# A change to a kernel

A Trainium2 kernel in raw Bass. Each change is traced through the code before it is run; then its result is given, and at the end why.

## The inputs

From the reference program:

~~~python
kernel_name = 'mk_perceiver_d1_seqx_r2_258c3a'
~~~

The reference program's inputs, by name, type and shape:

~~~text
x: float32 [16, 64, 512]
ctx_1024: float32 [16, 1601, 512]
mask_BxSxS2_ik1: int32 [16, 64, 1601]
L0_xattn_gamma: float32 [512]
L0_xattn_beta: float32 [512]
L0_attn_W_qkv: float32 [1536, 512]
L0_attn_W_out: float32 [512, 512]
L0_ffn_router_w: float32 [8, 512]
L0_ffn_expert_w1: float32 [8, 2048, 512]
L0_ffn_expert_w2: float32 [8, 512, 2048]
~~~

## The kernel

This version passes the check below. Parts that the changes do not touch are left out, as marked.

~~~python
from contextlib import ExitStack
import concourse.bass as bass
from concourse import mybir
ALU = mybir.AluOpType
ACT = mybir.ActivationFunctionType
AX = mybir.AxisListType
F32 = mybir.dt.float32
F32R = mybir.dt.float32r
I32 = mybir.dt.int32
P = 128
BATCH, SEQ, D = 16, 64, 512
T = 1601
TILES = BATCH * SEQ // P
KC = D // P
BLK = 512
CHUNKS = -(-T // P)
T_REST = T - (CHUNKS - 1) * P
NBLK = -(-T // BLK)
EXPERTS, FFN = 8, 2048
FB = FFN // BLK
FC = FFN // P
WB, WBLK = 2 * FB, KC * BLK
# ... lines 23 to 25 left out
ROOM = TOKENS // P + 1
PLACES = EXPERTS * ROOM
ROW = 16
WIDTHS = (288, 320, 288, 272, 256, 248, 240, 240)
MORE = 15
WIDEST = max(WIDTHS)
KINDS = WIDTHS + (P,)
LAG = 2
RING = 4
UP_BANKS = 3
TURN = 7
# ... lines 37 to 43 left out
C_ID, C_TRI, C_ONE, C_ME, C_SPARE, C_EXP = 0, P, 2 * P, 3 * P, 3 * P + 1, 3 * P + 2
# ... lines 45 to 50 left out
RESTS = 3
LAST = TILES - 1
def fill_order():
    for which in ("wq", "wk", "m"):
        for n in range(KC):
            yield which, 0, n
    for kind in ("xq", "rest0", "rest1", "qr"):
        yield kind, 0, 0
    for which in ("wv", "vo"):
        for n in range(KC):
            yield which, 0, n
    for kind in ("xq", "rest0", "rest1"):
        yield kind, 1, 0
    for r in range(1, TILES):
        for n in range(NBLK):
            yield "p", r - 1, n
        for kind, t in (("logit", r - 3), ("xn", r - 2), ("qr", r), ("rank", r - 3), ("g", r - 2), ("s", r - 2),
                        ("u", r - 2), ("pt", r - 2), ("out", r - 2), ("xq", r + 1), ("rest0", r + 1),
                        ("rest1", r + 1), ("xr", r - 2)):
            if 0 <= t < TILES:
# ... lines 71 to 80 stand in the diff
def by_act(kind, t, n):
    if kind == "xn":
# ... lines 83 to 85 left out
def filled_at(kind, t, n=0):
    return FILL[kind, t, n] + 1
def copied_at(kind, t, n=0):
    i = FILL[kind, t, n]
    return ACTS[i], ACTS[:i + 1].count(ACTS[i])
def bank_at(kind, t, n=0):
    return NBLK + FILL[kind, t, n] % BANKS
def bank_before(kind, t, n=0):
    i = FILL[kind, t, n]
    return copied_at(*FILLS[i - BANKS]) if i >= BANKS else None
def scored_at(j, blk):
    return j * (NBLK - 1) + blk + 1
def summed_at(j, blk):
    return j * NBLK + PV_ORDER.index(blk) + 1
class Steps:
    def __init__(self, engine, semaphore):
        self.engine, self.semaphore, self.before, self.n = engine, semaphore, 0, 0
# ... lines 103 to 106 left out
    def enter(self, turn, per_turn):
        self.start = self.before + self.n
        self.before, self.n, self.per_turn = turn * per_turn + self.start, 0, per_turn
    def leave(self, turns):
        assert self.n == self.per_turn, self.n
        self.before, self.n = self.start + turns * self.per_turn, 0
def tiles_in(width):
# ... lines 114 to 119 stand in the diff
PER_TURNED_TILE = [len(tiles_in(width)) * int(width > 2 * P) for width in KINDS]
class Window:
    def __init__(self, kind, turn=None):
        self.kind, self.turn, self.width = kind, turn, KINDS[kind]
        self.tiles = tiles_in(self.width)
        self.turned = self.width > 2 * P
        self.par, self.ring = kind % 2, kind % 3
    def at(self, per_window, k=0):
        base = sum(per_window[:self.kind]) + k
        return base if self.turn is None else self.turn * per_window[self.kind] + base
STATIC = [Window(kind) for kind in range(EXPERTS)]
def block_due(w, c):
    if c % 2:
        return None
    if c < 8:
        return w, 4 + c // 2
# ... lines 136 to 141 stand in the diff
    same = [v for v in STATIC[:w.kind] if not v.turned and (w.turned or v.par == w.par)]
    return same[-1].at(PER_TILE, len(same[-1].tiles)) if same else 0
def build(nc, x, ctx_in, ctx_turned, mask, gamma, beta, w_qkv, w_out, w_router, w1, w2, consts, acc):
    tokens_x = nc.dram_tensor("tokens_x", (TOKENS + P, D), F32, kind="Internal").ap()
    slots_m = nc.dram_tensor("slots_m", (PLACES * P, ROW), F32, kind="Internal").ap()
    with ExitStack() as stack:
        def sb(name, shape, dt=F32):
            return stack.enter_context(nc.sbuf_tensor(name, shape, dt))
        def sem(name):
            return stack.enter_context(nc.semaphore(name))
# ... lines 152 to 154 left out
        route = sb("route", [P, 1400])
        zeros = sb("zeros", [P, D])
# ... lines 157 to 164 stand in the diff
        yT = sb("yT", [P, KC, WIDEST])
# ... lines 166 to 174 stand in the diff
        hid = sb("hid", [P, 2, WIDEST])
        sb("arena_end", [P, 392])
        def view(at, *dims):
            n = 1
            for d in dims:
                n *= d
            a = arena[:, at:at + n]
            if len(dims) == 2:
                a = a.rearrange("p (a b) -> p a b", a=dims[0])
            if len(dims) == 3:
                a = a.rearrange("p (a b c) -> p a b c", a=dims[0], b=dims[1])
            return a
        ident = cst[:, C_ID:C_ID + P]
# ... lines 188 to 197 left out
        xn = arena[:, 4096:4608]
        xnT = view(4608, KC, P)
        gT = view(5120, KC, P)
        uu = arena[:, 5632:6144]
        xr = [arena[:, 6144 + i * D:6144 + (i + 1) * D] for i in range(2)]
        xrT = view(7168, KC, P)
# ... lines 204 to 207 left out
        bound = arena[:, 9793:9793 + T]
        prob = arena[:, 11394:11394 + T]
# ... lines 210 to 215 stand in the diff
        probT = view(37888, CHUNKS, P)
        xqT = view(39552, KC, P)
# ... lines 218 to 222 left out
        rest = [view(42632 + i * 2 * D, 2, D) for i in range(RESTS)]
        yb = [yb_space[:, i * D:(i + 1) * D] for i in range(2)]
        xg = [rows_space[:, t, :] for t in range(3)]
        xT_parts = [[xT[:, par, part, :].rearrange("p (k t) -> p k t", k=KC) for part in range(2)] for par in range(2)]
# ... lines 227 to 231 left out
        var, half = small[:, 9:10], small[:, 18:19]
# ... lines 233 to 236 left out
        at = [0]
        def rt(*dims):
            n = dims[0] * (dims[1] if len(dims) == 2 else 1)
            a = route[:, at[0]:at[0] + n]
            at[0] += n
            return a.rearrange("p (a b) -> p a b", a=dims[0]) if len(dims) == 2 else a
        logit, logit2, tmp, rank = rt(EXPERTS), rt(EXPERTS), rt(EXPERTS), rt(EXPERTS)
# ... lines 244 to 248 left out
        best, low, posf, token = rt(TOP_K), rt(1), rt(TOP_K), rt(1)
        ratio = [rt(1) for _ in range(2)]
# ... lines 251 to 257 stand in the diff
        order_f, count_p, over, lots, base = (rt(EXPERTS) for _ in range(5))
        step_order, step_base, ends = rt(EXPERTS), rt(EXPERTS), rt(EXPERTS + 1)
# ... lines 260 to 264 left out
        more_e, more_at = rt(MORE).bitcast(I32), rt(MORE).bitcast(I32)
        assert at[0] <= 1400
        ps = stack.enter_context(nc.psum_tensor("ps", [P, 8 * BLK], F32))
        def bank(i, n=1):
            return ps[:, i * BLK:(i + n) * BLK]
        x_in, x1_in, x_rest_in, cst_in, gb_in = sem("x_in"), sem("x1_in"), sem("x_rest_in"), sem("cst_in"), sem("gb_in")
        wq_in, wk_in, wv_in, wo_in, rw_in = sem("wq_in"), sem("wk_in"), sem("wv_in"), sem("wo_in"), sem("rw_in")
        ctx_here = [sem(f"ctx_here{b}") for b in range(NBLK - 1)]
        ctxT_here = [sem(f"ctxT_here{b}") for b in range(NBLK - 1)]
        rest_here = [sem(f"rest_here{i}") for i in range(RESTS)]
        mask_in = sem("mask_in")
        v_own, p_own = sem("v_own"), sem("p_own")
        xq_ready = sem("xq_ready")
        filled = sem("filled")
        copied = {True: sem("copied_by_act"), False: sem("copied_by_dve")}
        scored = sem("scored")
# ... lines 281 to 284 left out
        pv_block = sem("pv_block")
# ... lines 286 to 300 left out
        order_ready, more_ready = sem("order_ready"), sem("more_ready")
        row_steps = sem("row_steps")
        m_here = sem("m_here")
        x_here = [sem(f"x_here{t}") for t in range(3)]
        raw_here = [sem(f"raw_here{j}") for j in range(WB)]
        w_high_ready, w_ready = sem("w_high_ready"), sem("w_ready")
        x_turned, x_high_ready, x_ready = sem("x_turned"), sem("x_high_ready"), sem("x_ready")
        up_done, gelu_done = sem("up_done"), sem("gelu_done")
        h_high_ready, h_ready = sem("h_high_ready"), sem("h_ready")
# ... lines 310 to 316 stand in the diff
        def load_block(eng, e, j):
            w, n = (w2, j // 2) if j % 2 else (w1, j // 2)
            eng.dma_start(w_raw[j], w[bass.ds(e, 1), :, n * WBLK:(n + 1) * WBLK].rearrange("o p n -> p (o n)")
                          ).then_inc(raw_here[j], 16)
        def wait_past(eng, semaphore, value):
            if not isinstance(value, int) or value > 0:
                eng.wait_ge(semaphore, value)
        def tile_of(j):
            return res[:, j * D:(j + 1) * D]
        def runs(j):
            return 0 <= j < TILES
        def carry_waits(dve):
            dve.memset(small[:, 20:21], 0.0)
        def carry_pool_waits(pool, own, column=22):
# ... lines 331 to 335 left out
        def wait_copied(eng, kind, t, n=0):
            act, count = copied_at(kind, t, n)
            eng.wait_ge(copied[act], count)
# ... lines 339 to 348 stand in the diff
                if p >= RESTS:
                    sp.wait_ge(pv_block, summed_at(p - RESTS, NBLK - 1))
                for b in range(2):
                    sp.dma_start(rest[p % RESTS][0:T_REST, b, :], ctx_in[2 * p + b, (CHUNKS - 1) * P:T, :]
                                 ).then_inc(rest_here[p % RESTS], 16)
            def load_turned(p, blk):
                if p >= 1:
                    sp.wait_ge(scored, scored_at(p - 1, blk))
# ... lines 357 to 363 left out
            def store_sum(t):
                act, count = copied_at("out", t)
                sp.wait_ge(copied[act], count)
                sp.dma_start(acc[t * P:(t + 1) * P, :], tile_of(t)).then_inc(acc_set, 16)
# ... lines 368 to 385 left out
            sp.dma_start(slots_m.rearrange("(p s) d -> p s d", p=P), nobody).then_inc(zero_out, 16)
            sp.dma_start(tokens_x[TOKENS:TOKENS + P, :], zeros[:]).then_inc(zero_out, 16)
            sp.dma_start(acc[TOKENS:TOKENS + P, :], zeros[:]).then_inc(acc_set, 16)
# ... lines 389 to 397 left out
            for r in range(1, TILES):
                if runs(r + 1):
# ... lines 400 to 419 stand in the diff
                store_token(t)
            sp.wait_ge(acc_set, 16 * (TILES + 1))
            for par in range(2):
                sp.wait_ge(x_out[par], 16 * (TILES // 2))
            sp.wait_ge(order_ready, 1)
            for w in STATIC[1:]:
                e = sp.value_load(order_i[0:1, w.kind:w.kind + 1], min_val=0, max_val=EXPERTS - 1)
                before = STATIC[w.kind - 1]
                for f in range(FB):
                    sp.wait_ge(up_done, before.at(PER_CHUNK, 4 * f + 4))
                    load_block(sp, e, 2 * f)
                    sp.wait_ge(down_done, before.at(PER_CHUNK, 4 * f + 4))
# ... lines 432 to 445 stand in the diff
            def bounds(p):
# ... lines 447 to 450 left out
                pool.tensor_scalar(bound, mask_sb, 0, MASKED - LIMIT, ALU.is_equal, ALU.mult).then_inc(bound_ready, 1)
            def add_bias(j):
                pool.wait_ge(xq_ready, j + 1)
                carry_pool_waits(pool, own)
                pool.tensor_tensor(tile_of(j), tile_of(j), bet, ALU.add).then_inc(biased, 1)
# ... lines 456 to 470 left out
            pool.iota(row_no, pattern=[[1, PLACES]], base=0, channel_multiplier=PLACES).then_inc(row_counted, 1)
# ... lines 472 to 486 left out
                send(t)
# ... lines 488 to 511 stand in the diff
            pool.wait_ge(order_ready, 1)
            for w in STATIC[1:]:
                fetch(w, pool.value_load(row_i[0:1, w.kind:w.kind + 1], min_val=0, max_val=(EXPERTS - 1) * ROOM * P))
                if w.kind == 2:
# ... lines 516 to 534 stand in the diff
            def open_fill(kind, t, n=0):
                if (prev := bank_before(kind, t, n)) is not None:
# ... lines 537 to 539 left out
            def turn_weights(kind, raw, hc):
                o = open_fill(kind, 0, hc)
                for k in range(KC):
                    mm = pe.transpose(o[:, k * P:(k + 1) * P], raw[:, k, hc * P:(hc + 1) * P], ident)
                mm.then_inc(filled, 1)
            def fold(kind, left, right):
                for m in range(KC):
                    o = open_fill(kind, 0, m)
                    for hc in range(KC):
                        mm = pe.matmul(o, left[:, hc, m * P:(m + 1) * P], right[:, hc, :],
                                       start=(hc == 0), stop=(hc == KC - 1))
                    mm.then_inc(filled, 1)
# ... lines 552 to 578 left out
            def rest_scores(p):
                wait_copied(pe, "rest1", p)
                o = open_fill("qr", p)
                for k in range(KC):
                    for b in range(2):
                        mm = pe.matmul(o[64 * b:64 * b + 64, 0:T_REST], xqT[:, k, 64 * b:64 * b + 64],
                                       ctxT_rest[:, b, k, :], start=(k == 0), stop=(k == KC - 1))
                mm.then_inc(filled, 1)
            def turn_prob(j):
                pe.wait_ge(exp_done, j + 1)
                for n, blk in enumerate(PV_ORDER):
                    o = open_fill("p", j, n)
                    for c in range(4 * blk, min(4 * blk + 4, CHUNKS)):
                        m = P if c < CHUNKS - 1 else T_REST
                        rows = prob_by_row[:, blk, c % 4, :] if blk < NBLK - 1 else prob[:, c * P:T]
                        mm = pe.transpose(o[0:m, (c % 4) * P:(c % 4 + 1) * P], rows, ident)
                    mm.then_inc(filled, 1)
            def sums(j, blk):
                n = PV_ORDER.index(blk)
                if n == 0 and j >= 1:
                    pe.wait_ge(att_read, j)
                wait_copied(pe, "p", j, n)
                if blk < NBLK - 1:
                    pe.wait_ge(ctx_here[blk], j * 32 + 32)
                else:
                    pe.wait_ge(rest_here[j % RESTS], j // RESTS * 32 + 32)
                chunks = range(4 * blk, min(4 * blk + 4, CHUNKS))
# ... lines 606 to 612 stand in the diff
                mm.then_inc(pv_block, 1)
# ... lines 614 to 616 left out
            def keys(t):
                wait_copied(pe, "xn", t)
                o = open_fill("g", t)
                for hc in range(KC):
                    for k in range(KC):
                        mm = pe.matmul(o[:, hc * P:(hc + 1) * P], scores_w[:, k, hc * P:(hc + 1) * P], xnT[:, k, :],
                                       start=(k == 0), stop=(k == KC - 1))
                mm.then_inc(filled, 1)
            def own_scores(t):
                wait_copied(pe, "g", t)
                o = open_fill("s", t)
                for k in range(KC):
                    mm = pe.matmul(o[:, 0:P], gT[:, k, :], xnT[:, k, :], start=(k == 0), stop=(k == KC - 1))
                mm.then_inc(filled, 1)
# ... lines 631 to 636 left out
            def turn_own_probs(t):
                wait_copied(pe, "s", t)
                o = open_fill("pt", t)
                pe.transpose(o[:, 0:P], pr, ident).then_inc(filled, 1)
            def weigh(t):
                wait_copied(pe, "pt", t)
                wait_copied(pe, "u", t)
                o = open_fill("out", t)
                pe.matmul(o, prT, uu, start=True, stop=True).then_inc(filled, 1)
            def turn_second(t):
                pe.wait_ge(xn2_ready, t + 1)
                turn_rows("xr", t, xr[t % 2])
            def router(t):
                wait_copied(pe, "xr", t)
                if t == 0:
                    pe.wait_ge(rw_in, 16)
                o = open_fill("logit", t)
                for k in range(KC):
                    mm = pe.matmul(o[:, 0:EXPERTS], xrT[:, k, :], rw_sb[:, k, :], start=(k == 0), stop=(k == KC - 1))
                mm.then_inc(filled, 1)
            def ranks(t):
                par = t % 2
                pe.wait_ge(picked, t + 1)
                o = open_fill("rank", t)[:, 0:EXPERTS]
                pe.matmul(o, before_me, both[par], start=True, stop=False)
                pe.matmul(o, ones, cum[t], start=False, stop=True).then_inc(filled, 1)
# ... lines 663 to 723 left out
            sums(LAST, PV_ORDER[2])
# ... lines 725 to 745 stand in the diff
            pe.matmul(bank(6)[:, 0:EXPERTS], ones, cum[TILES], start=True, stop=True).then_inc(count_done, 1)
# ... lines 747 to 755 stand in the diff
                if t == 0:
                    pe.wait_ge(yT_by_act, w.at(PER_TURNED, 2))
                    pe.wait_ge(yT_by_dve, w.at(PER_TURNED, 2))
                else:
                    pe.wait_ge(y_ready, w.at(PER_TILE, t))
                for d in range(KC):
                    mm = pe.transpose(bank(TURN)[0:m, d * P:(d + 1) * P], yT[:, d, a:a + m], ident)
                mm.then_inc(y_turned, 1)
            def up(w, c):
# ... lines 765 to 767 left out
                if c == 0:
                    pe.wait_ge(x_ready, w.at(PER_TILE, len(w.tiles)))
                if c >= UP_BANKS:
                    pe.wait_ge(gelu_done, w.at(PER_CHUNK, c - UP_BANKS + 1))
                else:
                    wait_past(pe, gelu_done, w.at(PER_CHUNK, 0))
# ... lines 774 to 781 left out
            def down(w, c):
# ... lines 783 to 807 left out
                mm.then_inc(down_done, 1)
            for t in range(len(STATIC[0].tiles)):
                turn_x(STATIC[0], t)
            for w in STATIC:
                last = STATIC[w.kind - 1] if w.kind else None
                then = STATIC[w.kind + 1] if w.kind + 1 < EXPERTS else None
                for c in range(FC):
# ... lines 815 to 821 left out
                    if c in (9, 11, 13) and then and (c - 9) // 2 < len(then.tiles):
# ... lines 823 to 842 stand in the diff
                act.wait_ge(filled, filled_at(kind, t, n))
                o = bank(bank_at(kind, t, n))
                act.copy(dst, shown(o) if shown else o).then_inc(copied[True], 1)
            def by_chunk(o):
                return o.rearrange("p (k t) -> p k t", k=KC)
            def copy_query(p):
                act.wait_ge(filled, filled_at("xq", p))
                act.mul(xqT, by_chunk(bank(bank_at("xq", p))), SCALE).then_inc(copied[True], 1)
# ... lines 851 to 863 left out
            def own_exps(t):
                act.wait_ge(top_ready, t + 1)
                if t == 0:
                    act.wait_ge(pr_clear, 1)
                else:
                    act.wait_ge(filled, filled_at("pt", t - 1))
                o = bank(bank_at("s", t))
                for b in range(2):
                    q = slice(64 * b, 64 * b + 64)
                    e = nc.scalar.activation(pr[q, 64 * b:64 * b + 64], o[q, 64 * b:64 * b + 64], ACT.Exp,
                                             bias=own_negtop[q, :], scale=SCALE, accum_out=own_sum[q, :])
                e.then_inc(copied[True], 1)
            def gate_exp(t):
                act.wait_ge(picked, t + 1)
                nc.scalar.activation(ratio[t % 2], ratio[t % 2], ACT.Exp).then_inc(ratio_ready, 1)
            def split_high(w, j):
                act.wait_ge(raw_here[j], w.at([1] * len(KINDS), 1) * 16)
                act.copy(w_high[j], w_raw[j]).then_inc(w_high_ready, 1)
# ... lines 882 to 916 left out
            copy_fill("xn", LAST - 1, xnT, shown=by_chunk)
# ... lines 918 to 935 stand in the diff
                wait_past(act, h_ready, w.at(PER_CHUNK, c - 1))
                nc.scalar.activation(hid[:, c % 2, 0:w.width], bank(c % UP_BANKS)[:, 0:w.width], ACT.Gelu).then_inc(gelu_done, 1)
            def high_h(w, c):
                act.wait_ge(gelu_done, w.at(PER_CHUNK, c + 1))
                wait_past(act, down_done, w.at(PER_CHUNK, c - RING + 1))
                act.copy(h_ring[:, c % RING, 0, 0:w.width], hid[:, c % 2, 0:w.width]).then_inc(h_high_ready, 1)
# ... lines 942 to 948 stand in the diff
                wait_past(act, y_turned, w.at(PER_TURNED_TILE))
                for d in range(2):
                    act.copy(yT[:, d, 0:w.width], bank(UP_BANKS + d)[:, 0:w.width]).then_inc(yT_by_act, 1)
# ... lines 952 to 954 left out
            for w in STATIC:
                last = STATIC[w.kind - 1] if w.kind else None
                then = STATIC[w.kind + 1] if w.kind + 1 < EXPERTS else None
                for c in range(FC):
# ... lines 959 to 962 left out
                    if (due := block_due(w.kind, c)):
# ... lines 964 to 980 stand in the diff
            def rsqrt_start(v, variance):
                own.then_next(dve.tensor_scalar(v, variance, EPS, None, ALU.add))
# ... lines 983 to 1000 left out
            def copy_fill(kind, n, dst):
                dve.wait_ge(filled, filled_at(kind, 0, n))
                dve.tensor_copy(dst, bank(bank_at(kind, 0, n))).then_inc(copied[False], 1)
# ... lines 1004 to 1046 left out
            def tops(t):
                dve.wait_ge(filled, filled_at("s", t))
                o = bank(bank_at("s", t))
                for b in range(2):
                    q = slice(64 * b, 64 * b + 64)
                    own.then_next(dve.tensor_reduce(own_top[q, :], o[q, 64 * b:64 * b + 64], AX.X, ALU.max))
                dve.tensor_scalar(own_negtop, own_top, -SCALE, None, ALU.mult).then_inc(top_ready, 1)
            def copy_pt(t):
                wait_copied(dve, "s", t)
                own.then_next(dve.reciprocal(own_inv, own_sum))
                dve.wait_ge(filled, filled_at("pt", t))
                dve.tensor_copy(prT, bank(bank_at("pt", t))[:, 0:P]).then_inc(copied[False], 1)
            def second_norm(t):
                dve.wait_ge(filled, filled_at("out", t))
                dve.scalar_tensor_tensor(out=tile_of(t), in0=bank(bank_at("out", t)), scalar=own_inv,
                                         in1=tile_of(t), op0=ALU.mult, op1=ALU.add).then_inc(copied[False], 1)
                wait_copied(dve, "out", t)
                if t >= 2:
                    dve.wait_ge(filled, filled_at("xr", t - 2))
                    dve.wait_ge(x_out[t % 2], t // 2 * 16)
                normalize(xr[t % 2], tile_of(t)).then_inc(xn2_ready, 1)
# ... lines 1068 to 1070 left out
                dve.tensor_copy(logit, bank(bank_at("logit", t))[:, 0:EXPERTS]).then_inc(copied[False], 1)
# ... lines 1072 to 1090 left out
                dve.tensor_tensor(rank, bank(bank_at("rank", t))[:, 0:EXPERTS], room_row, ALU.add).then_inc(copied[False], 1)
# ... lines 1092 to 1103 left out
            def split_low(w, j):
                dve.wait_ge(w_high_ready, w.at(PER_BLOCK, j + 1))
                dve.tensor_tensor(w_low[j], w_raw[j], w_high[j].bitcast(F32), ALU.subtract).then_inc(w_ready, 1)
# ... lines 1107 to 1127 left out
            for r in range(1, TILES):
# ... lines 1129 to 1135 left out
                if runs(r - 2):
                    tops(r - 2)
                    copy_pt(r - 2)
                    second_norm(r - 2)
# ... lines 1140 to 1159 stand in the diff
            own.then_next(dve.scalar_tensor_tensor(out=key, in0=count, scalar=float(EXPERTS), in1=expert_key,
                                                   op0=ALU.mult, op1=ALU.subtract))
# ... lines 1162 to 1172 left out
            dve.tensor_scalar(row_i, order_f, float(ROOM * P), None, ALU.mult).then_inc(order_ready, 1)
            def count_more():
# ... lines 1175 to 1202 left out
                dve.tensor_scalar(more_at, more_f, base[:, 0:1], float((PLACES - 1) * P), ALU.add, ALU.min
                                  ).then_inc(more_ready, 1)
            def low_h(w, c):
                dve.wait_ge(h_high_ready, w.at(PER_CHUNK, c + 1))
                dve.tensor_tensor(h_ring[:, c % RING, 1, 0:w.width], hid[:, c % 2, 0:w.width],
                                  h_ring[:, c % RING, 0, 0:w.width].bitcast(F32), ALU.subtract).then_inc(h_ready, 1)
# ... lines 1209 to 1215 stand in the diff
                wait_past(dve, y_turned, w.at(PER_TURNED_TILE))
                for d in range(2, KC):
                    dve.tensor_copy(yT[:, d, 0:w.width], bank(UP_BANKS + d)[:, 0:w.width]).then_inc(yT_by_dve, 1)
            def gate(w, t):
                a, m = w.tiles[t]
                if w.turned:
                    dve.wait_ge(y_turned, w.at(PER_TURNED_TILE, t + 1))
                    y = bank(TURN)[0:m, :]
# ... lines 1224 to 1236 stand in the diff
            for w in STATIC:
                last = STATIC[w.kind - 1] if w.kind else None
                then = STATIC[w.kind + 1] if w.kind + 1 < EXPERTS else None
                for c in range(FC):
# ... lines 1241 to 1249 left out
                    if c in (3, 5, 7) and last and last.turned and (c - 3) // 2 < len(last.tiles):
                        gate(last, (c - 3) // 2)
                    if c in (9, 11, 13) and then and (c - 9) // 2 < len(then.tiles):
# ... lines 1253 to 1271 stand in the diff
    import concourse.bacc as bacc
    from concourse.bass_utils import run_bass_kernel_spmd
# ... lines 1274 to 1305 left out
~~~

## The check

Each version is built for the chip and then run in the instruction-level simulator with its race detector on. The run must end, and the outputs must be finite and agree with the reference within bounds. A version can fail by a data race, a semaphore race, a deadlock, NaN or inf, wrong values, a read of memory that it has not written, or a refusal by the build. The simulator fills memory that was never written with NaN and refuses most reads of bytes that still belong to an earlier tile.

## Change 1, to the kernel above

~~~diff
--- before.py
+++ after.py
@@ -71,10 +71,10 @@
                 yield kind, t, 0
     for n in range(NBLK):
         yield "p", LAST, n
-    for kind, t in (("logit", LAST - 2), ("xn", LAST - 1), ("rank", LAST - 2), ("g", LAST - 1), ("u", LAST - 1),
-                    ("s", LAST - 1), ("xn", LAST), ("g", LAST), ("pt", LAST - 1), ("s", LAST), ("out", LAST - 1),
-                    ("u", LAST), ("pt", LAST), ("xr", LAST - 1), ("out", LAST), ("logit", LAST - 1), ("xr", LAST),
-                    ("logit", LAST), ("rank", LAST - 1), ("rank", LAST)):
+    for kind, t in (("logit", LAST - 2), ("xn", LAST - 1), ("rank", LAST - 2), ("g", LAST - 1), ("s", LAST - 1),
+                    ("u", LAST - 1), ("pt", LAST - 1), ("xn", LAST), ("out", LAST - 1), ("g", LAST), ("s", LAST),
+                    ("u", LAST), ("xr", LAST - 1), ("pt", LAST), ("logit", LAST - 1), ("out", LAST),
+                    ("rank", LAST - 1), ("xr", LAST), ("logit", LAST), ("rank", LAST)):
         yield kind, t, 0
 FILLS = list(fill_order())
 FILL = {key: i for i, key in enumerate(FILLS)}
@@ -114,6 +114,7 @@
     return [(a, min(P, width - a)) for a in range(0, width, P)]
 PER_CHUNK = [FC] * len(KINDS)
 PER_BLOCK = [WB] * len(KINDS)
+PER_WINDOW = [1] * len(KINDS)
 PER_TILE = [len(tiles_in(width)) for width in KINDS]
 PER_THIRD = [[int(len(tiles_in(width)) > t) for width in KINDS] for t in range(3)]
 PER_TURNED = [2 * int(width > 2 * P) for width in KINDS]
@@ -136,6 +137,13 @@
     return (w + 1, c // 2 - 4) if w + 1 < EXPERTS else None
 def yb_of(w, t):
     return (w.at(PER_TILE, t)) % 2 if w.turn is None else 0
+def adds_before(w, half):
+    if w.turn is None:
+        return (w.at(PER_TILE) + 1 - half) // 2
+    return STATIC_ADDS[half] + (w.turn if half == 0 else 0)
+STATIC_ADDS = [(sum(PER_TILE[:EXPERTS]) + 1 - half) // 2 for half in range(2)]
+def turn_bank(w, t):
+    return TURN if w.kind or t == 0 else UP_BANKS + t - 1
 def y_bank(w, t):
     return UP_BANKS + 2 * w.par + t
 def y_free(w):
@@ -157,8 +165,8 @@
         row_no = sb("row_no", [P, PLACES], I32)[:]
         with nc.sbuf_tensor("arena", [P, 45704], F32) as arena:
             pass
-        with (nc.sbuf_tensor("before_b", [P, 13312], F32), nc.sbuf_tensor("w_raw_b", [P, 2, WBLK], F32) as w_raw_b,
-              nc.sbuf_tensor("before_a", [P, 8192], F32), nc.sbuf_tensor("w_raw_a", [P, 6, WBLK], F32) as w_raw_a):
+        with (nc.sbuf_tensor("before_raw", [P, 13312], F32), nc.sbuf_tensor("w_raw_a", [P, 6, WBLK], F32) as w_raw_a,
+              nc.sbuf_tensor("w_raw_b", [P, 2, WBLK], F32) as w_raw_b):
             pass
         high_c = sb("high_c", [P, 2, WBLK], F32R)
         h_ring = sb("h_ring", [P, RING, 2, WIDEST], F32R)
@@ -166,9 +174,9 @@
         sb("gap", [P, 256])
         high_a = sb("high_a", [P, 2, WBLK], F32R)
         yb_space = sb("yb_space", [P, 2 * D])
+        low_a = sb("low_a", [P, 6, WBLK], F32R)
         low_b = sb("low_b", [P, 2, WBLK], F32R)
         high_b = sb("high_b", [P, 4, WBLK], F32R)
-        low_a = sb("low_a", [P, 6, WBLK], F32R)
         rows_space = sb("rows_space", [P, 3, D])
         sb("rows_end", [P, 128])
         xT = sb("xT", [P, 2, 2, KC * WIDEST], F32R)
@@ -210,6 +218,7 @@
         prob_by_row = prob[:, 0:T - T_REST].rearrange("q (b p c) -> q b c p", p=P, c=BLK // P)
         ctxb = [view(13312 + i * 4096, 2, 4, D) for i in range(NBLK - 1)]
         ctxT = [view(25600 + i * 4096, 2, KC, BLK) for i in range(NBLK - 1)]
+        ctxb_last = [view(25600 + i * 4096, 2, 4, D) for i in range(NBLK - 1)]
         raw_q, raw_k = [view(17408 + i * WBLK, KC, D) for i in range(2)]
         turned_q, turned_k = [view(21504 + i * WBLK, KC, D) for i in range(2)]
         raw_v, raw_out, turned_v = raw_q, raw_k, turned_q
@@ -251,7 +260,7 @@
         pos = [rt(TOP_K).bitcast(I32) for _ in range(2)]
         meta = [rt(TOP_K, ROW) for _ in range(2)]
         meta_i = [m.bitcast(I32) for m in meta]
-        ahead = [[rt(ROW) for _ in range(3)] for _ in range(3)]
+        ahead = [rt(3, ROW) for _ in range(3)]
         room_row, capacity = rt(EXPERTS), rt(EXPERTS)
         count, key, place = rt(EXPERTS), rt(EXPERTS), rt(EXPERTS)
         pairs, pairs2 = rt(EXPERTS, EXPERTS), rt(EXPERTS, EXPERTS)
@@ -310,7 +319,7 @@
         down_done = sem("down_done")
         yT_by_act, yT_by_dve = sem("yT_by_act"), sem("yT_by_dve")
         y_turned, y_ready = sem("y_turned"), sem("y_ready")
-        added = sem("added")
+        added = [sem(f"added{half}") for half in range(2)]
         block = stack.enter_context(nc.Block())
         def in_use(eng):
             return eng.value_load(used[0:1, :], min_val=0, max_val=MORE)
@@ -339,10 +348,12 @@
         @block.sync
         def _(sp):
             def load_ctx(p, blk):
-                if p >= 1:
+                if p == LAST:
+                    sp.wait_ge(scored, scored_at(LAST, blk))
+                elif p >= 1:
                     sp.wait_ge(pv_block, summed_at(p - 1, blk))
                 for b in range(2):
-                    sp.dma_start(ctxb[blk][:, b, :, :],
+                    sp.dma_start((ctxb_last if p == LAST else ctxb)[blk][:, b, :, :],
                                  ctx_in[2 * p + b, blk * BLK:(blk + 1) * BLK, :].rearrange("(p c) d -> p c d", p=P)
                                  ).then_inc(ctx_here[blk], 16)
             def load_rest(p):
@@ -400,20 +411,22 @@
                     for blk in range(NBLK - 1):
                         load_turned(r + 1, blk)
                 for blk in range(NBLK - 1):
-                    if r == LAST:
-                        sp.wait_ge(scored, scored_at(LAST, blk))
-                        load_block(sp, 0, 2 * blk)
-                        load_block(sp, 0, 2 * blk + 1)
-                    if blk == NBLK - 2 and runs(r - 2):
+                    if r < LAST and blk == NBLK - 2 and runs(r - 2):
                         store_sum(r - 2)
                     load_ctx(r, blk)
                     if blk == 0 and runs(r + 2):
                         load_mask(r + 2)
                         load_rest(r + 2)
+                if r == LAST:
+                    for blk in range(NBLK - 1):
+                        sp.wait_ge(pv_block, summed_at(LAST - 1, blk))
+                        load_block(sp, 0, 2 * blk)
+                        load_block(sp, 0, 2 * blk + 1)
+                    store_sum(r - 2)
                 if runs(r - 2):
                     store_token(r - 2)
+            sp.wait_ge(pv_block, summed_at(LAST, 0))
             for j in range(6, WB):
-                sp.wait_ge(pv_block, summed_at(LAST, 0))
                 load_block(sp, 0, j)
             for t in (LAST - 1, LAST):
                 store_sum(t)
@@ -432,14 +445,15 @@
                     load_block(sp, e, 2 * f + 1)
             sp.wait_ge(more_ready, 1)
             more = in_use(sp)
-            with sp.Fori(0, MORE) as i:
-                with sp.If(more > i):
-                    w = Window(EXPERTS, i)
-                    e = sp.value_load(more_e[0:1, bass.ds(i, 1)], min_val=0, max_val=EXPERTS - 1)
-                    sp.wait_ge(up_done, w.at(PER_CHUNK))
-                    sp.wait_ge(down_done, w.at(PER_CHUNK))
-                    for j in range(WB):
-                        load_block(sp, e, j)
+            with sp.If(more > 0):
+                with sp.Fori(0, MORE) as i:
+                    with sp.If(more > i):
+                        w = Window(EXPERTS, i)
+                        e = sp.value_load(more_e[0:1, bass.ds(i, 1)], min_val=0, max_val=EXPERTS - 1)
+                        sp.wait_ge(up_done, w.at(PER_CHUNK))
+                        sp.wait_ge(down_done, w.at(PER_CHUNK))
+                        for j in range(WB):
+                            load_block(sp, e, j)
         @block.gpsimd
         def _(pool):
             own = Steps(pool, p_own)
@@ -488,24 +502,27 @@
             places_kept(TILES)
             rows = Steps(pool, row_steps)
             def fetch(w, row):
-                for t, (a, m) in enumerate(w.tiles):
-                    pool.dma_start(ahead[w.ring][t][0:m, :], slots_m[bass.ds(row + a, m), :]).then_inc(m_here, 16)
+                n = len(w.tiles)
+                pool.dma_start(ahead[w.ring][:, 0:n, :], slots_m[bass.ds(row, n * P), :].rearrange("(t p) d -> p t d", p=P)
+                               ).then_inc(m_here, 16)
                 wait_past(pool, x_turned, w.at(PER_TILE))
-                pool.wait_ge(m_here, w.at(PER_TILE, len(w.tiles)) * 16)
+                pool.wait_ge(m_here, w.at(PER_WINDOW, 1) * 16)
                 for t, (a, m) in enumerate(w.tiles):
                     carry_pool_waits(pool, rows, 27)
                     pool.indirect_dma_start(
                         out=xg[t][0:m, :], out_offset=None, in_=tokens_x,
-                        in_offset=bass.IndirectOffsetOnAxis(ap=ahead[w.ring][t].bitcast(I32)[0:m, 1:2], axis=0)
+                        in_offset=bass.IndirectOffsetOnAxis(ap=ahead[w.ring][:, t, :].bitcast(I32)[0:m, 1:2], axis=0)
                     ).then_inc(x_here[t], 16)
             def add(w):
+                for half in range(2):
+                    wait_past(pool, added[half], adds_before(w, half) * 16)
                 for t, (a, m) in enumerate(w.tiles):
                     pool.wait_ge(y_ready, w.at(PER_TILE, t + 1))
                     carry_pool_waits(pool, own)
                     pool.indirect_dma_start(
-                        out=acc, out_offset=bass.IndirectOffsetOnAxis(ap=ahead[w.ring][t].bitcast(I32)[0:m, 1:2], axis=0),
-                        in_=yb[yb_of(w, t)][0:m, :], in_offset=None, compute_op=ALU.add).then_inc(added, 16)
-                    pool.wait_ge(added, w.at(PER_TILE, t + 1) * 16)
+                        out=acc, out_offset=bass.IndirectOffsetOnAxis(ap=ahead[w.ring][:, t, :].bitcast(I32)[0:m, 1:2],
+                                                                      axis=0),
+                        in_=yb[yb_of(w, t)][0:m, :], in_offset=None, compute_op=ALU.add).then_inc(added[yb_of(w, t)], 16)
             for par in range(2):
                 pool.wait_ge(x_out[par], 16 * (TILES // 2))
             fetch(STATIC[0], 0)
@@ -516,19 +533,23 @@
                     pool.wait_ge(acc_set, 16 * (TILES + 1))
                 if w.kind >= 2:
                     add(STATIC[w.kind - 2])
+            pool.wait_ge(more_ready, 1)
+            more = in_use(pool)
             add(STATIC[-2])
             add(STATIC[-1])
-            pool.wait_ge(more_ready, 1)
-            more = in_use(pool)
-            with pool.Fori(0, MORE) as i:
-                own.enter(i, 1)
-                rows.enter(i, 1)
-                with pool.If(more > i):
-                    w = Window(EXPERTS, i)
-                    fetch(w, pool.value_load(more_at[0:1, bass.ds(i, 1)], min_val=0, max_val=(PLACES - 1) * P))
-                    add(w)
-                own.leave(MORE)
-                rows.leave(MORE)
+            with pool.If(more > 0):
+                with pool.Fori(0, MORE) as i:
+                    own.enter(i, 1)
+                    rows.enter(i, 1)
+                    with pool.If(more > i):
+                        w = Window(EXPERTS, i)
+                        fetch(w, pool.value_load(more_at[0:1, bass.ds(i, 1)], min_val=0, max_val=(PLACES - 1) * P))
+                        add(w)
+                        pool.wait_ge(added[0], (adds_before(w, 0) + 1) * 16)
+                    own.leave(MORE)
+                    rows.leave(MORE)
+            for half in range(2):
+                pool.wait_ge(added[half], STATIC_ADDS[half] * 16)
         @block.tensor
         def _(pe):
             att_ps = bank(NBLK - 1)
@@ -606,7 +627,8 @@
                 for c in chunks:
                     m = P if c < CHUNKS - 1 else T_REST
                     for b in range(2):
-                        rows = ctxb[blk][:, b, c % 4, :] if blk < NBLK - 1 else rest[j % RESTS][0:T_REST, b, :]
+                        here = ctxb_last if j == LAST else ctxb
+                        rows = here[blk][:, b, c % 4, :] if blk < NBLK - 1 else rest[j % RESTS][0:T_REST, b, :]
                         mm = pe.matmul(att_ps[64 * b:64 * b + 64, :], probT[0:m, c, 64 * b:64 * b + 64], rows,
                                        start=(n == 0 and c == chunks[0]),
                                        stop=(n == NBLK - 1 and c == chunks[-1]))
@@ -725,21 +747,21 @@
             ranks(LAST - 2)
             sums(LAST, PV_ORDER[3])
             keys(LAST - 1)
+            own_scores(LAST - 1)
             values(LAST - 1)
-            own_scores(LAST - 1)
+            turn_own_probs(LAST - 1)
             turn_first(LAST)
+            weigh(LAST - 1)
             keys(LAST)
-            turn_own_probs(LAST - 1)
             own_scores(LAST)
-            weigh(LAST - 1)
             values(LAST)
+            turn_second(LAST - 1)
             turn_own_probs(LAST)
-            turn_second(LAST - 1)
+            router(LAST - 1)
             weigh(LAST)
-            router(LAST - 1)
+            ranks(LAST - 1)
             turn_second(LAST)
             router(LAST)
-            ranks(LAST - 1)
             ranks(LAST)
             for kind, t, n in FILLS[-BANKS:]:
                 wait_copied(pe, kind, t, n)
@@ -747,9 +769,11 @@
             def turn_x(w, t):
                 a, m = w.tiles[t]
                 pe.wait_ge(x_here[t], w.at(PER_THIRD[t], 1) * 16)
-                wait_past(pe, x_ready, w.at(PER_TILE, t))
+                if w.kind:
+                    pe.wait_ge(x_ready, w.at(PER_TILE, t))
+                o = bank(turn_bank(w, t))
                 for k in range(KC):
-                    mm = pe.transpose(bank(TURN)[:, k * P:k * P + m], xg[t][0:m, k * P:(k + 1) * P], ident[0:m, 0:m])
+                    mm = pe.transpose(o[:, k * P:k * P + m], xg[t][0:m, k * P:(k + 1) * P], ident[0:m, 0:m])
                 mm.then_inc(x_turned, 1)
             def turn_y(w, t):
                 a, m = w.tiles[t]
@@ -823,20 +847,22 @@
                         if c == 9 and last and last.turned:
                             pe.wait_ge(y_ready, last.at(PER_TILE, len(last.tiles)))
                         turn_x(then, (c - 9) // 2)
+                if w.kind == 1:
+                    pe.wait_ge(more_ready, 1)
+                    more = in_use(pe)
             for c in range(FC - LAG, FC):
                 down(STATIC[-1], c)
-            pe.wait_ge(more_ready, 1)
-            more = in_use(pe)
-            with pe.Fori(0, MORE) as i:
-                with pe.If(more > i):
-                    w = Window(EXPERTS, i)
-                    turn_x(w, 0)
-                    for c in range(FC):
-                        up(w, c)
-                        if c >= LAG:
-                            down(w, c - LAG)
-                    for c in range(FC - LAG, FC):
-                        down(w, c)
+            with pe.If(more > 0):
+                with pe.Fori(0, MORE) as i:
+                    with pe.If(more > i):
+                        w = Window(EXPERTS, i)
+                        turn_x(w, 0)
+                        for c in range(FC):
+                            up(w, c)
+                            if c >= LAG:
+                                down(w, c - LAG)
+                        for c in range(FC - LAG, FC):
+                            down(w, c)
         @block.scalar
         def _(act):
             def copy_fill(kind, t, dst, n=0, shown=None):
@@ -918,18 +944,18 @@
             gate_exp(LAST - 2)
             for j in range(2):
                 split_high(STATIC[0], j)
+            copy_fill("g", LAST - 1, gT, shown=by_chunk)
+            own_exps(LAST - 1)
+            copy_fill("u", LAST - 1, uu)
             act.wait_ge(pv_block, NBLK * TILES)
-            split_high(STATIC[0], 2)
-            copy_fill("g", LAST - 1, gT, shown=by_chunk)
-            copy_fill("u", LAST - 1, uu)
-            own_exps(LAST - 1)
             copy_fill("g", LAST, gT, shown=by_chunk)
             own_exps(LAST)
             copy_fill("u", LAST, uu)
             copy_fill("xr", LAST - 1, xrT, shown=by_chunk)
+            split_high(STATIC[0], 2)
+            gate_exp(LAST - 1)
+            copy_fill("xr", LAST, xrT, shown=by_chunk)
             split_high(STATIC[0], 3)
-            copy_fill("xr", LAST, xrT, shown=by_chunk)
-            gate_exp(LAST - 1)
             gate_exp(LAST)
             def gelu(w, c):
                 act.wait_ge(up_done, w.at(PER_CHUNK, c + 1))
@@ -942,7 +968,7 @@
             def high_x(w, t):
                 a, m = w.tiles[t]
                 act.wait_ge(x_turned, w.at(PER_TILE, t + 1))
-                act.copy(xT_parts[w.par][0][:, :, a:a + m], bank(TURN).rearrange("p (k t) -> p k t", k=KC)[:, :, 0:m]
+                act.copy(xT_parts[w.par][0][:, :, a:a + m], bank(turn_bank(w, t)).rearrange("p (k t) -> p k t", k=KC)[:, :, 0:m]
                          ).then_inc(x_high_ready, 1)
             def keep_y(w):
                 act.wait_ge(down_done, w.at(PER_CHUNK, FC))
@@ -964,17 +990,19 @@
                         split_high(STATIC[due[0]], due[1])
                     if c in (9, 11, 13) and then and (c - 9) // 2 < len(then.tiles):
                         high_x(then, (c - 9) // 2)
-            act.wait_ge(more_ready, 1)
-            more = in_use(act)
-            with act.Fori(0, MORE) as i:
-                with act.If(more > i):
-                    w = Window(EXPERTS, i)
-                    for j in range(WB):
-                        split_high(w, j)
-                    high_x(w, 0)
-                    for c in range(FC):
-                        gelu(w, c)
-                        high_h(w, c)
+                if w.kind == 1:
+                    act.wait_ge(more_ready, 1)
+                    more = in_use(act)
+            with act.If(more > 0):
+                with act.Fori(0, MORE) as i:
+                    with act.If(more > i):
+                        w = Window(EXPERTS, i)
+                        for j in range(WB):
+                            split_high(w, j)
+                        high_x(w, 0)
+                        for c in range(FC):
+                            gelu(w, c)
+                            high_h(w, c)
         @block.vector
         def _(dve):
             own = Steps(dve, v_own)
@@ -1140,20 +1168,22 @@
                 attended(r - 1)
                 first_norm(r - 1)
             route_first(LAST - 2)
+            for j in range(2):
+                split_low(STATIC[0], j)
             route_second(LAST - 2)
             attended(LAST)
+            tops(LAST - 1)
             first_norm(LAST)
-            tops(LAST - 1)
+            copy_pt(LAST - 1)
             dve.wait_ge(filled, filled_at("xn", LAST))
             dve.tensor_copy(xnT, bank(bank_at("xn", LAST)).rearrange("p (k t) -> p k t", k=KC)).then_inc(copied[False], 1)
-            copy_pt(LAST - 1)
+            second_norm(LAST - 1)
             tops(LAST)
-            second_norm(LAST - 1)
             copy_pt(LAST)
+            route_first(LAST - 1)
             second_norm(LAST)
-            route_first(LAST - 1)
+            route_second(LAST - 1)
             route_first(LAST)
-            route_second(LAST - 1)
             route_second(LAST)
             dve.wait_ge(count_done, 1)
             own.then_next(dve.tensor_copy(count, bank(6)[:, 0:EXPERTS]))
@@ -1209,7 +1239,7 @@
             def low_x(w, t):
                 a, m = w.tiles[t]
                 dve.wait_ge(x_high_ready, w.at(PER_TILE, t + 1))
-                dve.tensor_tensor(xT_parts[w.par][1][:, :, a:a + m], bank(TURN).rearrange("p (k t) -> p k t", k=KC)[:, :, 0:m],
+                dve.tensor_tensor(xT_parts[w.par][1][:, :, a:a + m], bank(turn_bank(w, t)).rearrange("p (k t) -> p k t", k=KC)[:, :, 0:m],
                                   xT_parts[w.par][0][:, :, a:a + m].bitcast(F32), ALU.subtract).then_inc(x_ready, 1)
             def keep_y(w):
                 dve.wait_ge(down_done, w.at(PER_CHUNK, FC))
@@ -1224,13 +1254,13 @@
                 else:
                     dve.wait_ge(down_done, w.at(PER_CHUNK, FC))
                     y = bank(y_bank(w, t))[0:m, :]
-                dve.wait_ge(m_here, w.at(PER_TILE, len(w.tiles)) * 16)
+                dve.wait_ge(m_here, w.at(PER_WINDOW, 1) * 16)
                 if w.turn is None:
-                    wait_past(dve, added, (w.at(PER_TILE, t) - 1) * 16)
+                    wait_past(dve, added[yb_of(w, t)], w.at(PER_TILE, t) // 2 * 16)
                 else:
-                    dve.wait_ge(added, w.at(PER_TILE) * 16)
-                dve.tensor_scalar(yb[yb_of(w, t)][0:m, :], y, ahead[w.ring][t][0:m, 0:1], None, ALU.mult).then_inc(y_ready, 1)
-            for j in range(4):
+                    dve.wait_ge(added[0], adds_before(w, 0) * 16)
+                dve.tensor_scalar(yb[yb_of(w, t)][0:m, :], y, ahead[w.ring][0:m, t, 0:1], None, ALU.mult).then_inc(y_ready, 1)
+            for j in range(2, 4):
                 split_low(STATIC[0], j)
             for t in range(len(STATIC[0].tiles)):
                 low_x(STATIC[0], t)
@@ -1253,19 +1283,21 @@
                         low_x(then, (c - 9) // 2)
                 if w.kind == 0:
                     count_more()
+                if w.kind == 1:
+                    dve.wait_ge(more_ready, 1)
+                    more = in_use(dve)
             for t in range(len(STATIC[-1].tiles)):
                 gate(STATIC[-1], t)
-            dve.wait_ge(more_ready, 1)
-            more = in_use(dve)
-            with dve.Fori(0, MORE) as i:
-                with dve.If(more > i):
-                    w = Window(EXPERTS, i)
-                    for j in range(WB):
-                        split_low(w, j)
-                    low_x(w, 0)
-                    for c in range(FC):
-                        low_h(w, c)
-                    gate(w, 0)
+            with dve.If(more > 0):
+                with dve.Fori(0, MORE) as i:
+                    with dve.If(more > i):
+                        w = Window(EXPERTS, i)
+                        for j in range(WB):
+                            split_low(w, j)
+                        low_x(w, 0)
+                        for c in range(FC):
+                            low_h(w, c)
+                        gate(w, 0)
 def kernel(x, ctx_1024, mask_BxSxS2_ik1, L0_xattn_gamma, L0_xattn_beta, L0_attn_W_qkv, L0_attn_W_out,
            L0_ffn_router_w, L0_ffn_expert_w1, L0_ffn_expert_w2):
     import numpy as np
~~~

### Trace

1. The hunks in order.
 - Tail of `fill_order` reordered.
 - `PER_WINDOW`, `adds_before`, `STATIC_ADDS` and `turn_bank` added.
 - `w_raw_a`/`w_raw_b` and `low_a`/`low_b`/`high_b` swap addresses.
 - `ctxb_last` at arena 25600.
 - `ahead` becomes one [3, ROW] tile per ring.
 - `added` splits into two semaphores.
 - SP: last context loads go to `ctxb_last`; expert 0 blocks wait on `pv_block`.
 - All engines: `If(more > 0)` around the loop; all but SP read `more` earlier.
 - Pool: one row DMA per window; `add` waits per half.
 - PE, ACT, DVE: tail orders; `turn_x` for window 0 uses banks TURN, 3 and 4.

2. Tail fills against PE order. PE calls: keys(L-1)=g, own_scores=s, values=u, pt, turn_first(L)=xn, weigh=out, keys(L)=g, s, u, turn_second(L-1)=xr, pt(L), router(L-1)=logit, weigh(L)=out, ranks(L-1)=rank, xr(L), logit(L), rank(L). The tuple gives g, s, u, pt, xn, out, g, s, u, xr, pt, logit, out, rank, xr, logit, rank. They match, as do the leading logit, xn and rank.

3. ACT copies in fill order: g, s, u (L-1), g, s, u (L), xr(L-1), xr(L). ACT issues g, own_exps, u, g, own_exps, u, xr, xr: a match. DVE fills are pt(L-1), xn(L), out(L-1), pt(L), logit(L-1), out(L), rank(L-1), logit(L), rank(L). DVE issues copy_pt(L-1), xn copy, second_norm(L-1), copy_pt(L), route_first(L-1), second_norm(L), route_second(L-1), route_first(L), route_second(L). These match, if `by_act` assigns only xn(LAST) to DVE, which its partly printed body leaves open but the code before agrees with.

4. Is there a cycle? `tops(L-1)` needs s(L-1), before `first_norm(L)`; s needs only g(L-1) copied, and ACT does that before waiting `pv_block` 16-style totals. PE's sums(LAST, last) precedes keys. attended(LAST) needs the completed sums. turn_first(L) follows turn_own_probs(L-1), which needs own_exps(L-1), needing `top_ready`. DVE's tops(L-1) comes before first_norm. It proceeds. DVE's copy_pt(L-1) waits for pt, which PE issues before xn(L). weigh(L-1) needs pt and u copied, available. second_norm(L-1) needs out. tops(L) needs s(L), from keys(L) needing xn(L), copied by DVE earlier. No cycle.

5. Do single-copy scratch buffers survive? `xnT` is rewritten for L after filled xn(L); PE is in order and filled xn(L) is counted after u(L-1), whose completion follows the matmuls reading `xnT`. `gT` for L: g(L) fill follows s(L-1). `uu` for L: u(L) fill follows out(L-1). `prT` for L: pt(L) follows out(L-1). `pr` for L: own_exps waits filled pt(L-1). `own_sum` is overwritten by own_exps(L) while copy_pt(L-1) reads it: own_exps(L) waits `top_ready` L+1, set by tops(L), later on DVE. `own_negtop` written by tops(L) is read by own_exps(L-1): copy_pt(L-1) waited s(L-1) copied. `own_inv` for L comes after second_norm(L-1) on DVE, whose `wait_copied(out)` covers it.

6. Router scratch: `logit` is shared. Old order ran route_first(L) before route_second(L-1); the new order finishes L-1 first, which is the loop's simpler pattern. `ratio[t % 2]`: gate_exp(L-1) waits `picked`. It now stands before copy xr(L). Needed: picked(L-1), from route_first(L-1), which needs logit(L-1), which needs xr(L-1) copied, just before. DVE's earlier split_low does not block it. `split_high(2)` precedes gate_exp(L-1): it waits `raw_here[2]`, loaded by SP after `pv_block` of LAST-1, blk 1. Reachable.

7. Bank waits: a fill at i waits for copied i-BANKS. Each prior copy is issued in order. xr(L) on ACT after gate_exp(L-1): PE ranks(L-1) waits `picked` only; rank fill waits for older copies. No loop.

8. Memory placement. The arena is 45704 words. New: before_raw 0–13312, `w_raw_a` 13312–25600 (6×2048), `w_raw_b` 25600–29696. Old: `w_raw_b` 13312–17408, `w_raw_a` 25600–37888. The loader now puts blocks 0–5 over `ctxb` 0..2 (13312–25600), each 4096 wide: blocks 2blk and 2blk+1 exactly over `ctxb[blk]`, and waits `pv_block` of summed_at(LAST-1, blk). The last reader of `ctxb[blk]` is sums(LAST-1, blk), since LAST reads `ctxb_last`. This closes if `w_raw` indexes a then b.

9. `ctxb_last[blk]` at 25600+4096·blk is over `ctxT[blk]`, last read by scores of LAST; the wait `scored_at(LAST, blk)` covers it. Its write happens after ctxT(LAST) loaded and read. Blocks 6, 7 at 25600–29696 overlie `ctxb_last[0]`; the wait `summed_at(LAST, 0)` covers it. Is `scored` reaching LAST possible before load_ctx(LAST)? In the old code the same wait preceded load_ctx(LAST), so yes.

10. Counts: `ctx_here[blk]` waits j*32+32, with the same number of DMAs. Store_sum(LAST-2) moves after the weight loads: those wait sums(LAST-1), which PE performs without needing that store. DVE's second_norm does not wait on the store.

11. High/low areas after the arena block. They begin after `high_c`, `h_ring`, `yT`, gap, `high_a`, `yb_space`, all overlaid on the arena from 0 or after the raws? The inner `with` frees its space, so `high_c` begins at the arena's base: 0–4096. `h_ring`: RING·2·320 = 2560, to 6656. `yT` 4·320 = 1280, to 7936. gap 256, to 8192. `high_a` 4096, to 12288. `yb_space` 1024, to 13312. This lands exactly at the raws. If the raws must be skipped, the region from `low_a` onward would begin at 13312, on top of them, unless an omitted line reserves it.

12. Correcting step 11: the diff context and the print show `high_c`, `h_ring`, `yT`, gap, `high_a`, `yb_space`, then the low areas. Hunk `@@ -166,9` begins at `sb("gap")`… and the first hunk's `high_c`, `h_ring` fill 163–164, `yT` is 165. So before the lows no omission exists, and the order is as listed.The regions match the diff's own arithmetic: `low_b` 13312–17408 lay exactly on the old `w_raw_b`, and `low_a` on the old `w_raw_a`. The subtraction in `split_low` is in place. New: `low_a` 13312–25600 and `low_b` 25600–29696 lie on their raws again, and `high_b` is 29696–37888. Rows then start at 37888 and `arena_end` closes at 45704, as before. No growth, no misalignment.

13. `high_b` now lies on `ctxb_last[1]` and `[2]`. Which block uses it is left out, but blocks 0 and 1 could not have used the old `high_b`, since ACT splits them before the `pv_block` total while sums(LAST) read `ctxb`. Block 2 is split after `act.wait_ge(pv_block, NBLK * TILES)`, so all PV reads are done.

14. Early `split_low` 0 and 1: they need `w_high_ready`, after gate_exp(LAST-2), whose `picked` comes from route_first(LAST-2), earlier on DVE. SP reaches those loads through sums(LAST-1). No cycle.

15. Window 0 turns: tiles 0, 1, 2 use banks 7, 3, 4. Bank 3 held attention, read before xn(LAST) could be made. Bank 4 is a fill bank, covered by the `FILLS[-BANKS:]` waits. count_done uses bank 6. `down` writes 3 and 4 only after `up` at c == 0 waited for all `x_ready`. The dropped wait guarded only bank reuse.

16. `added`: PER_TILE is 3,3,3,3,2,2,2,2, sum 20, so STATIC_ADDS is 10 and 10. Tile g waits `g // 2 * 16` on half g % 2: g=0: 0; g=2: 16 on half 0; g=19: 144 on half 1. Each half has one DMA in flight because the next needs its `y_ready`. For window 1, base 3: halves 2 and 1, correct. Extra turn i: half 0 waits 10+i.

17. Accumulates within one window now overlap in time. One expert's tiles name different tokens; the skill page on DMA warns only of the same bytes. Spare rows could coincide if, say, a 288-wide window were filled below 160 places. Zero-like contributions there touch no token row.

18. `ahead` reuse: fetch(3) writes `ahead[0]`, whose indices add(0) read; `add` no longer ends with a wait. Is this read open? add(0) was issued earlier on Pool, and the Trainium skill's DMA page says the Q7 cores compute SWDGE descriptors, so the offsets are consumed in generating them, ahead of the later DMA on that queue. How the detector attributes the read is not printed. This remains the thinnest order. `yb` as source is covered by `added[half]`, and the gate column was read before `y_ready`.

19. Row DMA: [128, n, 16] from n·128 rows; static top is 63·128+384, inside 72·128; extra top is 71·128+128 = 9216, exactly the end. `m_here` rises 16 per window, matching `w.at(PER_WINDOW, 1) * 16`.

20. `more` is read after window 1, while DVE issues count_more after window 0, so no engine blocks it. The outer If skips whole loops on all engines alike.

21. Forecast: orders, addresses and counts agree. The riskiest new access is fetch(w) over `ahead` used by add(w-3), ordered only by Pool's issue and descriptor generation; overlapping accumulates into `acc` are second. If either fails, it is a data race; a pass is somewhat likelier.

Verdict before the run: it passes the check (chance of passing: 63 in 100).

### Result

The version failed with a semaphore race.

~~~text
SemaphoreRace: PE (I-2473) waits for semaphore $110 ctx_here0 >= 224, which can be met by SP (I-237) (incremented it to 208), SP (I-238) (incremented it to 224) and also by SP (I-250) (incremented it to 240), SP (I-251) (incremented it to 256): on hardware the wait may pass after either.
~~~

## Trying a fix

`TILES` is 8, so `LAST` is 7. `sums(6, 0)` on PE waits for `ctx_here0` at `6 * 32 + 32` = 224. SP (I-237) and (I-238), the two loads of tile 6, raise it to 208 and 224; (I-250) and (I-251), the loads of tile 7, raise it to 240 and 256. The old `load_ctx(7, 0)` waited for `summed_at(6, 0)`, hence for PE past that wait. The new branch waits only for `scored_at(LAST, blk)`. PE likely signals that before it sums tile 6, so it orders the new increments after neither PE's wait nor tile 6's completions. The separate buffer cures the overwrite, not the shared count. SP must see the earlier loads complete: `LAST * 32` on each `ctx_here[blk]`. Waiting for `pv_block` again would undo the early load. All three blocks share this branch.

~~~diff
--- before.py
+++ after.py
@@ -351,4 +351,5 @@
                 if p == LAST:
                     sp.wait_ge(scored, scored_at(LAST, blk))
+                    sp.wait_ge(ctx_here[blk], LAST * 32)
                 elif p >= 1:
                     sp.wait_ge(pv_block, summed_at(p - 1, blk))
~~~

The increments to 240 and 256 now come after both counted ones, so the wait for 224 is safe, likewise on `ctx_here[1]` and `ctx_here[2]`. SP already issued all the loads it waits for, so no cycle arises, and no count or space changes. What may have been hidden is the row DMA of `fetch` over `ahead` that `add` three windows back still uses, or accumulates into `acc` that overlap. Those leave a real chance of a data race. Chance of passing: 66 in 100.

The patched version failed with a data race.

~~~text
RaceCondition: Single-core race (core 0)
WRITE(route) without proper synchronization with prior op READ(route) that updates added1 to 16, but this WRITE only waited on added1 >= 0. The current op is SDMA packets on SWDGE queue 0 (qPoolDynamic) engines 0,1,2,3,4,5,6,7,8,9,10,11,12,13,14,15 (#31 on engine 0).
Prior Instruction I-905 :  PL DMACopy out=[dt.float32@out_0_set:[[512, 1152], [1, 512]]] in=[dt.float32@yb_space_set+512:[[1024, 128], [1, 512]], dt.int32@route_set+261:[[1400, 128], [1, 1]], R[Pool_last_index_903]] queue=qPoolDynamic mode=Copy oob_is_err=True cce_op=AluOpType.add single_packet=False ant_dge_precooked=False  update:S[added1]+=16
[cut]
~~~

### A second try, on top of the first

The first fault is gone; one it hid now shows. I-905 is a Pool indirect accumulate from `yb[1]` that raises `added1` to 16, so it is tile 1 of window 0. The offset column `route_set+261` is thus in `ahead[0]`. The later writer of `route` is cut from the message, but its queue is Pool's, and the next row DMA into `ahead[0]` is that of `fetch(STATIC[3])`. It comes before `add(STATIC[1])`, the first place to wait for window 0's adds; hence `added1 >= 0`. The change removed the wait after every add, as step 18 feared. The fetch must wait for both halves up to window `kind - 3`, which is `adds_before(STATIC[w.kind - 2], half)`. Extra windows need nothing: `add(STATIC[-1])` already waited past window 5, and each turn ends with its own wait.

~~~diff
--- before.py
+++ after.py
@@ -504,4 +504,7 @@
             rows = Steps(pool, row_steps)
             def fetch(w, row):
+                if w.turn is None and w.kind >= 3:
+                    for half in range(2):
+                        pool.wait_ge(added[half], adds_before(STATIC[w.kind - 2], half) * 16)
                 n = len(w.tiles)
                 pool.dma_start(ahead[w.ring][:, 0:n, :], slots_m[bass.ds(row, n * P), :].rearrange("(t p) d -> p t d", p=P)
~~~

For window 3 the waits are 2 and 1 adds, all three of window 0, issued one iteration earlier, so they can be met. The same holds for windows 4 to 7, and no later add on either half has yet been issued. The overlapping accumulates of window 0 came before this fetch and raised no report, which is encouraging. Later windows, the extra loop or the final values could still hold another fault. Chance of passing: 76 in 100.

The patched version passed the check.

The pass confirms both waits together; it was not run on a chip. The patch cures both reported faults. It gives up the overlap of tile 7's load of a block with tile 6's load of the same block, and of row DMAs with adds three windows back. "the first place to wait for window 0's adds" holds only for Pool: DVE's `gate` waits on `added` earlier. Try 1's "likely" guesses at PE's left-out order.

## Why change 1 failed

The rule comes from the first message and agrees with the Trainium skill's DMA page: two DMAs in flight on one semaphore can fill each other's count. Between such DMAs, an uncounted increment is safe only when ordered after the wait or after the increments that the wait counts. The removed `pv_block` wait gave the first. A chip could pass the wait while part of tile 6's context in `ctxb[0]` has not landed, so this is real harm, not only a checker objection (not run on a chip).

The second rule comes from the second message: the race detector holds the offset column as read until the add is known complete, in this kernel by a wait for its completion count. A row DMA that rewrites `ahead[kind % 3]` must therefore come after those counts. Before the change, `pool.wait_ge(added, w.at(PER_TILE, t + 1) * 16)` after each add supplied that. No run shows whether a chip would have used overwritten offsets here.

The trace in hindsight. Step 10 stopped short: "`ctx_here[blk]` waits j*32+32, with the same number of DMAs." The counts are right, but it looked only at the totals and never asked which DMAs could be in flight at the wait for j = 6. Step 9 checked the new `scored` wait for bytes and reachability, but not what the removed `pv_block` wait had also ordered. The diff prints both waits, and `fill_order` puts `"p", r - 1` in round r, so tile 6's sums share round 7 with tile 7's scores.

Step 18's suspicion deserved more weight, as the second run shows. It named the pair, `fetch(3)` and `add(0)`, and then leaned on Pool's issue order and descriptor generation, which the race detector does not accept as the end of the read. The patched version orders the pair by the `added` counts.

Step 4 calls the `pv_block` totals "16-style", yet `mm.then_inc(pv_block, 1)` adds one. Step 17's "160 places" has no printed source. Step 20's "`more` is read after window 1" holds only for PE, ACT and DVE: Pool reads it after its loop over the static windows, and SP still reads it after its own.

To carry over. When a DMA's destination gets its own buffer and its reuse wait is dropped, check whether that wait also kept earlier DMAs on the same semaphore from being in flight with it; final counts that still agree do not show this. When a completion wait is dropped, check every buffer that the DMA reads, its offsets included.
